# A change to a kernel

A Trainium2 kernel in Tile for eight cores. Each change is traced through the code before it is run; then its result is given, and at the end why.

## The inputs

From the reference program:

~~~python
kernel_name = 'mk_macaron_d1_jaxref_r4_c7fbf4'
~~~

The reference program's inputs, by name, type and shape, before any split over the cores:

~~~text
L0_attn_hidden_states: bfloat16 [8, 512, 256]
L0_attn_Wq: bfloat16 [256, 256]
L0_attn_bq: bfloat16 [256]
L0_attn_Wk: bfloat16 [256, 256]
L0_attn_bk: bfloat16 [256]
L0_attn_Wv: bfloat16 [256, 256]
L0_attn_bv: bfloat16 [256]
L0_ffn_gamma1: bfloat16 [256]
L0_ffn_Wq: bfloat16 [256, 256]
L0_ffn_bq: bfloat16 [256]
L0_ffn_Wdown: bfloat16 [256, 64]
L0_ffn_bdown: bfloat16 [64]
L0_ffn_Wup: bfloat16 [64, 512]
L0_ffn_bup: bfloat16 [512]
L0_ffn_Wo: bfloat16 [256, 256]
L0_ffn_bo: bfloat16 [256]
L0_ffn_gamma2: bfloat16 [256]
L0_ffn_Wg: bfloat16 [256, 8]
L0_ffn_bg: bfloat16 [8]
L0_ffn_We: bfloat16 [8, 256, 256]
~~~

## The kernel

This version passes the check below.

~~~python
import random
import contextlib
import ml_dtypes
import numpy as np
from concourse import bass, mybir
BF = mybir.dt.bfloat16
F32 = mybir.dt.float32
ALU = mybir.AluOpType
AF = mybir.ActivationFunctionType
AX = mybir.AxisListType
def input_shard_spec():
    return {"L0_attn_hidden_states": (("core_a", "core_b", "hbm"), None, None)}
def kernel(tc, ins, outs):
    nc = tc.nc
    out = outs[0]
    x_in = ins["L0_attn_hidden_states"]
    pe, dve, act, pool, sp = nc.tensor, nc.vector, nc.scalar, nc.gpsimd, nc.sync
    bf = ml_dtypes.bfloat16
    part = np.arange(128)
    par = np.stack([(part // 32) % 2 == q for q in range(2)], 1)
    cst = np.concatenate([np.eye(128), -np.eye(128), par], 1).astype(bf)
    cst_d = nc.inline_tensor(cst, "c_cst")
    col = np.arange(512)
    mask_a = np.stack([((part // 16) % 2 == r) for r in range(2)])
    mask_b = np.stack([np.where((col // 16) % 2 == r, 0.0, -1e30) for r in range(2)])
    mask_d = nc.inline_tensor(np.concatenate([mask_a, mask_b], 1).astype(bf), "c_mask")
    B1, B2, B3, B4 = (1.5, 3.0, 1.5, 3.0)
    OPT = (0, 1, 0, 1, 2)
    NZ = (0, 0.0)
    PMASK = [(0, 0, 0, 0, 0, 0, 0, 0), (0, 1, 0, 1, 0, 1, 0, 1), (0, 1, 1, 1, 0, 1, 1, 1), (1, 1, 1, 1, 1, 1, 1, 1)][OPT[1]]
    HBENG = [["dve", "dve"], ["dve", "act"], ["act", "act"]][OPT[4]]
    OENG = [{"pool": 0.65}, {"dve": 0.335}][OPT[2]]
    class Bank:
        def __init__(self):
            self.left, self.slot = 0, None
        def f(self, shape=(512,)):
            t = banks[self.slot]
            return t[:] if len(shape) == 1 else t[:].rearrange(
                "p (a b) -> p a b" if len(shape) == 2 else "p (a b c) -> p a b c", **dict(zip("abc", shape)))
        def h(self):
            return bbanks[self.slot][:]
    class Task:
        __slots__ = ("engs", "fn", "deps", "kids", "acq", "uses", "tail", "n", "ready", "end", "eng", "idx", "spare", "nmm", "bias", "prio", "start", "w", "cols", "kw")
    tasks, writer, readers = [], {}, {}
    bias = [0.0]
    release = {}
    def op(engs, fn, r=(), w=(), spare=0, nmm=1, cols=0, kw=1.0):
        t = Task()
        t.engs, t.fn, t.kids, t.n, t.ready, t.idx, t.spare = engs, fn, [], 0, 0.0, len(tasks), spare
        t.nmm, t.bias, t.w, t.cols, t.kw = nmm, bias[0], w, cols, kw
        deps = {}
        for k in r:
            if k in writer:
                deps[writer[k]] = 1
            t.ready = max(t.ready, release.get(k, 0.0)) if not isinstance(k, Bank) else t.ready
        for k in w:
            if k in writer:
                deps[writer[k]] = 1
            for d in readers.get(k, ()):
                deps[d] = 1
        t.deps = list(deps)
        t.uses = {k for k in list(r) + list(w) if isinstance(k, Bank)}
        t.acq = [k for k in t.uses if k.left == 0]
        for k in t.uses:
            k.left += 1
        for k in r:
            readers.setdefault(k, []).append(t)
        for k in w:
            writer[k] = t
            readers[k] = []
        for d in t.deps:
            d.kids.append(t)
        tasks.append(t)
        return t
    def lat(a, b):
        return 0.19 if a != b else (0.02 if a == "pe" else 0.13)
    def run():
        rng = random.Random(NZ[0])
        for t in reversed(tasks):
            c = min(t.engs.values())
            t.tail = c + max([0.19 + k.tail for k in t.kids], default=0.0)
            t.prio = t.tail + t.bias + (rng.gauss(0.0, NZ[1]) if NZ[1] else 0.0)
        names = ["pe", "dve", "act", "pool"]
        free = dict.fromkeys(names, 0.0)
        slots = [(0.0, k) for k in range(8)]
        pend = {t: len(t.deps) for t in tasks}
        avail = [t for t in tasks if not t.deps]
        now, order, done = 0.0, [], 0
        tick, seen, warm = 1.64, 0.0, 0
        slot, block = 62, 0.0
        def at(t, e):
            return max([t.ready] + [d.end + lat(d.eng, e) for d in t.deps])
        while done < len(tasks):
            nxt, hit = [], False
            nfree = sum(1 for f, _ in slots if f <= now)
            for e in names:
                if free[e] > now:
                    nxt.append(free[e])
                    continue
                best = None
                for t in avail:
                    if e not in t.engs:
                        continue
                    a = at(t, e)
                    if a > now:
                        nxt.append(a)
                        continue
                    if t.acq and nfree < len(t.acq) + t.spare:
                        continue
                    mine = now + t.engs[e]
                    if any(max(free[o], at(t, o), now) + c < mine - 1e-9 for o, c in t.engs.items() if o != e):
                        nxt.extend(max(free[o], at(t, o)) for o in t.engs if o != e)
                        continue
                    if best is None or t.prio > best.prio:
                        best = t
                if best is None:
                    continue
                t = best
                hit = True
                t.eng, t.end = e, now + t.engs[e]
                t.start = now
                if e == "pe":
                    while now >= tick:
                        warm = (warm + 1) if seen >= 3060 else 0
                        tick, seen = tick + 3.4133, 0.0
                    seen += t.cols * t.kw
                    if t.cols:
                        t.end = now + t.engs[e] - t.cols / 1200 + t.cols / (1200 if not warm else 2400 if warm == 1 else 1950)
                        free[e] = t.end
                    for _ in range(2 * t.nmm):
                        slot += 1
                        if slot % 256 == 0:
                            here = now + t.engs[e] * _ / (2 * t.nmm)
                            wait = max(0.0, block + 3.65 - here)
                            block = here + wait
                            t.end += wait
                    free[e] = t.end
                free[e] = t.end
                avail.remove(t)
                done += 1
                slots.sort()
                for b in t.acq:
                    b.slot = slots.pop(0)[1]
                nfree -= len(t.acq)
                for b in t.uses:
                    b.left -= 1
                    if b.left == 0:
                        slots.append((t.end + 0.2, b.slot))
                order.append(t)
                for k in t.kids:
                    pend[k] -= 1
                    if pend[k] == 0:
                        avail.append(k)
                        nxt.append(at(k, e))
            if not hit:
                nxt.extend(f for f, _ in slots)
                now = min(x for x in nxt if x > now)
        with tc.manual_schedule():
            for t in order:
                t.fn(t.eng)
    with contextlib.ExitStack() as stack:
        cp = stack.enter_context(tc.sbuf_pool(name="const", bufs=1))
        x0 = cp.tile([128, 4, 256], BF, name="x0")
        xv = x_in.rearrange("o (i p) d -> p (o i) d", p=128)
        act.dma_start(out=x0[:, 0, :], in_=xv[:, 0, :])
        def wload(name, shape, src, eng):
            t = cp.tile(shape, BF, name=name)
            eng.dma_start(out=t[:], in_=src)
            return t
        I = lambda n: ins["L0_" + n]
        row = lambda n: I(n).rearrange("(o n) -> o n", o=1)
        chunk = lambda n: I(n).rearrange("(c p) n -> p c n", p=128)
        colv = lambda n: I(n).rearrange("(c p) -> p c", p=128)
        cst_t = wload("cst", [128, 258], cst_d[:, :], sp)
        ident, nident, mkb = cst_t[:, 0:128], cst_t[:, 128:256], cst_t[:, 256:258]
        act.dma_start(out=x0[:, 1:4, :], in_=xv[:, 1:4, :])
        act.preload_act_table_set("natural_log_exp_and_others")
        g1b = wload("g1b", [128, 2], colv("ffn_gamma1"), sp)
        Wd = wload("Wd", [128, 2, 64], chunk("ffn_Wdown"), sp)
        Wq = wload("Wq", [128, 2, 256], chunk("ffn_Wq"), pool)
        bd = wload("bd", [64, 1], I("ffn_bdown").rearrange("(p o) -> p o", o=1), pool)
        Wu = cp.tile([65, 512], BF, name="Wu")
        sp.dma_start(out=Wu[0:64], in_=I("ffn_Wup")[:, :])
        sp.dma_start(out=Wu[64:65], in_=row("ffn_bup"))
        bq = wload("bq", [1, 256], row("ffn_bq"), sp)
        msk = wload("msk", [2, 640], mask_d[:, :], sp)
        mA, mB = msk[:, 0:128], msk[:, 128:640]
        bo = cp.tile([128, 256], BF, name="bo")
        pool.dma_start(out=bo[:], in_=row("ffn_bo").to_broadcast([128, 256]))
        Wo = wload("Wo", [128, 2, 256], chunk("ffn_Wo"), sp)
        g2b = wload("g2b", [128, 2], colv("ffn_gamma2"), sp)
        Wg = wload("Wg", [128, 2, 8], chunk("ffn_Wg"), sp)
        bg = wload("bg", [1, 8], row("ffn_bg"), sp)
        We = cp.tile([128, 8, 2, 256], BF, name="We")
        for e in range(8):
            sp.dma_start(out=We[:, e], in_=I("ffn_We")[e].rearrange("(c p) n -> p c n", p=128))
        aWq = wload("aWq", [128, 2, 256], chunk("attn_Wq"), sp)
        aWk = wload("aWk", [128, 2, 256], chunk("attn_Wk"), sp)
        aWv = wload("aWv", [128, 2, 256], chunk("attn_Wv"), sp)
        abq = wload("abq", [128, 2], colv("attn_bq"), sp)
        abk = wload("abk", [128, 2], colv("attn_bk"), sp)
        abv = wload("abv", [1, 256], row("attn_bv"), sp)
        ones = cp.tile([128, 128], BF, name="ones")
        dve.memset(ones[:], 1.0)
        eps = cp.tile([128, 3], F32, name="eps")
        for k, v in enumerate((1e-11, 1e-5, 1e-6)):
            dve.memset(eps[:, k:k + 1], v)
        e11, e5, e6 = (eps[:, k:k + 1] for k in range(3))
        hdTs, VTs, qps = [], [], []
        for s in range(4):
            t = cp.tile([65, 128], BF, name=f"hdT{s}")
            dve.memset(t[64:65, :], 1.0)
            hdTs.append(t)
            t = cp.tile([128, 8, 32, 2], BF, name=f"qp{s}")
            dve.memset(t[:, :, 16:32, :], 0.0)
            qps.append(t)
        for s in range(4):
            t = cp.tile([128, 16, 48], BF, name=f"VT{s}")
            pool.memset(t[:, :, 32:48], 1.0)
            VTs.append(t)
        pp = stack.enter_context(tc.psum_pool(name="ps", bufs=1))
        banks = [pp.tile([128, 512], F32, name=f"bank{k}") for k in range(8)]
        bbanks = [b[:].bitcast(BF) for b in banks]
        def f32(name, src, key, at, eng="dve"):
            t = cp.tile(list(src.shape), F32, name=name)
            release[key + "b"] = at
            op({eng: 0.1}, lambda e: (dve if e == "dve" else pool).tensor_copy(out=t[:], in_=src), [key + "b"], [key])
            return t
        release.update({("x0", 0): 2.3, ("x0", 1): 3.4, ("x0", 2): 3.4, ("x0", 3): 3.4, "cst": 3.0, "Wdb": 4.3, "Wqb": 4.6, "Wu": 5.8,
                        "bq": 6.5, "msk": 7.2, "bo": 6.5, "Wo": 8.0, "Wgb": 9.5, "Web": 16.0, "aW": 18.5})
        g1 = f32("g1", g1b[:], "g1", 3.6)
        for c in range(2):
            op({"dve": 0.1}, lambda e, c=c: dve.tensor_scalar(out=Wd[:, c, :], in0=Wd[:, c, :], scalar1=g1[:, c:c + 1], scalar2=None, op0=ALU.mult), ["g1", "Wdb"], ["Wd" + "01"[c]])
        for c in range(2):
            op({"dve": 0.15}, lambda e, c=c: dve.tensor_scalar(out=Wq[:, c, :], in0=Wq[:, c, :], scalar1=g1[:, c:c + 1], scalar2=None, op0=ALU.mult), ["g1", "Wqb"], ["Wq" + "01"[c]])
        bdf = f32("bdf", bd[:], "bdf", 5.2)
        g2 = f32("g2", g2b[:], "g2", 9.0, "pool")
        for c in range(2):
            op({"pool": 0.15}, lambda e, c=c: pool.tensor_scalar(out=Wg[:, c, :], in0=Wg[:, c, :], scalar1=g2[:, c:c + 1], scalar2=0.0, op0=ALU.mult, op1=ALU.add), ["g2", "Wgb"], ["Wg" + "01"[c]])
        for ex in range(8):
            for c in range(2):
                op({"pool": 0.53}, lambda e, ex=ex, c=c: pool.tensor_scalar(out=We[:, ex, c, :], in0=We[:, ex, c, :], scalar1=g2[:, c:c + 1], scalar2=0.0, op0=ALU.mult, op1=ALU.add), ["g2", "Web"], [("We", ex, c)])
        mk = f32("mk", mkb, "mk", 3.2, "pool")
        abqf = f32("abqf", abq[:], "abqf", 19.5, "pool")
        abkf = f32("abkf", abk[:], "abkf", 19.5, "pool")
        mbq = cp.tile([128, 2, 2], F32, name="mbq")
        for c in range(2):
            op({"pool": 0.2}, lambda e, c=c: pool.tensor_tensor(out=mbq[:, :, c], in0=mk[:], in1=abqf[:, c:c + 1].to_broadcast([128, 2]), op=ALU.mult), ["mk", "abqf"], [("mbq", c)])
        def wide(t):
            v = t[:]
            while len(v.shape) > 2:
                v = v.rearrange("p a b c -> p (a b c)" if len(v.shape) == 4 else "p a b -> p (a b)")
            return v.bitcast(mybir.dt.uint32)
        E_ = {"dve": dve, "act": act, "pool": pool}
        def copy(e, out, in_):
            (act.copy if e == "act" else E_[e].tensor_copy)(out=out, in_=in_)
        def scale(e, out, in_, s):
            if e == "act":
                act.activation(out=out, in_=in_, func=AF.Copy, scale=s)
            else:
                E_[e].tensor_scalar(out=out, in0=in_, scalar1=s, scalar2=None, op0=ALU.mult)
        tiles = {}
        def T(name, i, shape, dt=BF):
            if (name, i) not in tiles:
                tiles[name, i] = cp.tile(shape, dt, name=f"{name}_{i}")
            return tiles[name, i]
        def stats(xt, kx, i):
            st, mv = T("st", i, [128, 6], F32), T("mv", i, [128, 2], F32)
            op({"dve": 0.335}, lambda e: dve.bn_stats(out=st[:], in_=xt[:, i, :]), [kx], [("st", i)])
            op({"dve": 0.075}, lambda e: dve.bn_aggr(out=mv[:], in_=st[:]), [("st", i)], [("mv", i)])
            return mv
        def rsqrt(i, name, src, ksrc, **kw):
            t, r = T(name + "l", i, [128, 1], F32), T(name, i, [128, 1], F32)
            op({"act": 0.19}, lambda e: act.activation(out=t[:], in_=src, func=AF.Ln, **kw), [ksrc], [(name + "l", i)])
            op({"act": 0.1}, lambda e: act.activation(out=r[:], in_=t[:], func=AF.Exp, scale=-0.5), [(name + "l", i)], [(name, i)])
            return r
        def norm(xt, kx, i, mv, r, kr, hb, eng):
            if eng == "dve":
                op({"dve": 0.32}, lambda e: dve.tensor_scalar(out=hb[:], in0=xt[:, i, :], scalar1=mv[:, 0:1], scalar2=r[:], op0=ALU.subtract, op1=ALU.mult), [kx, ("mv", i), kr], [("hb", i)])
            else:
                nb = T("nb", i, [128, 1], F32)
                op({"dve": 0.07}, lambda e: dve.scalar_tensor_tensor(out=nb[:], in0=mv[:, 0:1], scalar=-1.0, in1=r[:], op0=ALU.mult, op1=ALU.mult), [("mv", i), kr], [("nb", i)])
                op({"act": 0.4}, lambda e: act.activation(out=hb[:], in_=xt[:, i, :], func=AF.Identity, scale=r[:], bias=nb[:]), [kx, ("nb", i), kr], [("hb", i)])
        def transpose_in(hb, khb, i, name):
            hT = T(name, i, [128, 2, 128])
            ps = Bank()
            def tr(e):
                for c in range(2):
                    pe.transpose(ps.h()[:, 128 * c:128 * c + 128], hb[:, 128 * c:128 * c + 128], ident)
            op({"pe": 0.215}, tr, [khb, "cst"], [ps], nmm=2, cols=256, kw=1.0)
            op({"act": 0.28, "dve": 0.2}, lambda e: copy(e, hT[:].rearrange("p c n -> p (c n)"), ps.h()[:, 0:256]), [ps], [(name, i)])
            return hT
        def ffn(xt, nx, xo, no, i):
            kx = (nx, i)
            K = lambda n: (n, i)
            W = lambda name, shape, dt=BF: T(name, i, shape, dt)
            hdT, VT, qp = hdTs[i], VTs[i], qps[i]
            mv = stats(xt, kx, i)
            rsc = rsqrt(i, "rsc", mv[:, 1:2], K("mv"), scale=1.0 + 1e-6, bias=e11)
            hb = W("hb", [128, 256])
            norm(xt, kx, i, mv, rsc, K("rsc"), hb, HBENG[0])
            hT = transpose_in(hb, K("hb"), i, "hT")
            pd, pq, pk = Bank(), Bank(), Bank()
            def f_hd(e):
                for c in range(2):
                    pe.matmul(pd.f()[0:64, 0:128], lhsT=Wd[:, c, :], rhs=hT[:, c, :], start=c == 0, stop=c == 1)
            op({"pe": 0.22}, f_hd, [K("hT"), "Wd0", "Wd1"], [pd], nmm=2, cols=256, kw=1.0)
            op({"act": 0.25}, lambda e: act.activation(out=hdT[0:64, :], in_=pd.f()[0:64, 0:128], func=AF.Identity, bias=bdf[:, 0:1]), [pd, "bdf"], [K("hdT")])
            def f_q(e):
                for c in range(2):
                    pe.matmul(pq.f()[:, 0:256], lhsT=hT[:, c, :], rhs=Wq[:, c, :], start=False, stop=c == 1)
            op({"pe": 0.2}, lambda e: pe.matmul(pq.f()[:, 0:256], lhsT=ones[0:1, :], rhs=bq[0:1, :], start=True, stop=False), ["bq", K("hb")], [pq], cols=256, kw=0.01)
            op({"pe": 0.43}, f_q, [K("hT"), "Wq0", "Wq1"], [pq], nmm=2, cols=512, kw=1.0)
            op({"act": 0.28, "dve": 0.335}, lambda e: copy(e, qp[:, :, 0:16, :].rearrange("p y d q -> p y q d"), pq.f((16, 2, 16))[:, 0:8]), [pq], [K("qp")])
            op({"pe": 0.43}, lambda e: pe.matmul(pk.f(), lhsT=hdT[:], rhs=Wu[:], start=True, stop=True), [K("hdT"), "Wu"], [pk], cols=512, kw=0.5)
            kv = W("kv", [128, 8, 32, 2])
            op({"act": 0.48, "dve": 0.6}, lambda e: copy(e, kv[:].rearrange("p y d q -> p y q d"), pk.f((8, 2, 32))), [pk], [K("kv")])
            qT, kvT = W("qT", [128, 32, 16]), W("kvT", [128, 32, 16])
            op({"dve": 0.33}, lambda e: dve.transpose(out=wide(qT).rearrange("p (t y) -> p y t", y=8), in_=wide(qp).rearrange("p (y d) -> p y d", d=32)), [K("qp")], [K("qT")])
            op({"dve": 0.33}, lambda e: dve.transpose(out=wide(kvT).rearrange("p (t y) -> p y t", y=8), in_=wide(kv).rearrange("p (y d) -> p y d", d=32)), [K("kv")], [K("kvT")])
            S = Bank()
            op({"pe": 0.43}, lambda e: pe.matmul(S.f((16, 32)), lhsT=mA, rhs=mB.rearrange("p (n c) -> p n c", c=32), start=True, stop=False, skip_group_check=True), ["msk", K("qp")], [S], cols=512, kw=0.02)
            def f_s(e):
                sf = S.f((16, 32))
                for pr in range(16):
                    for b in range(4):
                        r = slice(32 * b, 32 * b + 16)
                        pe.matmul(sf[32 * b:32 * b + 32, pr, :], lhsT=qT[r, 2 * pr:2 * pr + 2, :], rhs=kvT[r, 2 * pr:2 * pr + 2, :], start=False, stop=False, skip_group_check=True)
            op({"pe": 0.5}, f_s, [K("qT"), K("kvT")], [S], nmm=64, cols=0, kw=1.0)
            mx = W("mx", [128, 16])
            op({"dve": 0.6}, lambda e: dve.tensor_reduce(out=mx[:], in_=S.f((16, 32)), axis=AX.X, op=ALU.max), [S], [K("mx")])
            op({"dve": 0.6}, lambda e: dve.transpose(out=VT[:, :, 0:32], in_=kvT[:].rearrange("p t h -> p (t h)")), [K("kvT")], [K("VT")])
            op({"pe": 0.43}, lambda e: pe.matmul(S.f((16, 32)), lhsT=nident, rhs=mx[:].unsqueeze(2).to_broadcast([128, 16, 32]), start=False, stop=True, skip_group_check=True), [K("mx")], [S], cols=512)
            Ex, ET = W("E", [128, 8, 32, 2]), W("ET", [128, 8, 32, 2])
            op({"act": 0.48}, lambda e: act.activation(out=Ex[:].rearrange("p y c q -> p y q c"), in_=S.f((8, 2, 32)), func=AF.Exp, scale=0.25), [S], [K("E")])
            op({"dve": 0.33}, lambda e: dve.transpose(out=wide(ET), in_=wide(Ex)), [K("E")], [K("ET")])
            PO = Bank()
            def f_av(e):
                po = PO.f((16, 32))
                for pr in range(16):
                    for b in range(4):
                        r = slice(32 * b, 32 * b + 32)
                        pe.matmul(po[r, pr, :], lhsT=VT[r, pr, 16:48], rhs=ET[r, pr // 2, :, pr % 2], start=pr == 0, stop=True, skip_group_check=True)
            op({"pe": 0.5}, f_av, [K("VT"), K("ET")], [PO], nmm=64, cols=0, kw=1.0)
            Ot, rc, Os = W("Ot", [128, 16, 32], F32), W("rc", [128, 16], F32), W("Os", [128, 256])
            op({"dve": 0.6}, lambda e: dve.transpose(out=Ot[:], in_=PO.f((32, 16)).rearrange("p t h -> p h t")), [PO], [K("Ot")])
            op({"dve": 0.165}, lambda e: dve.reciprocal(out=rc[:], in_=Ot[:, :, 16]), [K("Ot")], [K("rc")])
            op(OENG, lambda e: E_[e].tensor_tensor(out=Os[:].rearrange("p (h d) -> p h d", d=16), in0=Ot[:, :, 0:16], in1=rc[:].unsqueeze(2).to_broadcast([128, 16, 16]), op=ALU.mult), [K("Ot"), K("rc")], [K("Os")])
            OsT = transpose_in(Os, K("Os"), i, "OsT")
            rs = rsqrt(i, "rs", mv[:, 1:2], K("mv"), bias=e5)
            nm, u = W("nm", [128, 1], F32), W("u", [128, 256], F32)
            op({"pool": 0.23}, lambda e: pool.tensor_scalar(out=nm[:], in0=mv[:, 0:1], scalar1=rs[:], scalar2=-1.0, op0=ALU.mult, op1=ALU.mult), [K("mv"), K("rs")], [K("nm")])
            op({"pool": 0.53}, lambda e: pool.tensor_scalar(out=u[:], in0=xt[:, i, :], scalar1=rs[:], scalar2=nm[:], op0=ALU.mult, op1=ALU.add), [kx, K("nm"), K("rs")], [K("u")])
            op({"pool": 0.65}, lambda e: pool.tensor_tensor(out=u[:], in0=u[:], in1=bo[:], op=ALU.add), ["bo", K("u")], [K("u")])
            PY = Bank()
            def f_wo(e):
                for c in range(2):
                    pe.matmul(PY.f()[:, 0:256], lhsT=OsT[:, c, :], rhs=Wo[:, c, :], start=c == 0, stop=c == 1)
            op({"pe": 0.43}, f_wo, [K("OsT"), "Wo"], [PY], nmm=2, cols=512, kw=1.0)
            x1, ss, junk = W("x1", [128, 256], F32), W("ss", [128, 1], F32), W("junk", [128, 256])
            op({"dve": 0.335}, lambda e: dve.tensor_tensor(out=x1[:], in0=PY.f()[:, 0:256], in1=u[:], op=ALU.add), [PY, K("u")], [K("x1")])
            op({"act": 0.4}, lambda e: act.activation(out=junk[:], in_=x1[:], func=AF.Square, accum_out=ss[:]), [K("x1")], [K("ss"), K("junk")])
            r2 = rsqrt(i, "r2", ss[:], K("ss"), scale=1.0 / 256, bias=e6)
            h2 = W("h2", [128, 256])
            op({"act": 0.4, "dve": 0.32}, lambda e: scale(e, h2[:], x1[:], r2[:]), [K("x1"), K("r2")], [K("h2")])
            z = W("z", [128, 256], F32)
            op({"pool": 0.4}, lambda e: pool.tensor_scalar(out=z[:], in0=x1[:], scalar1=0.5, scalar2=0.0, op0=ALU.mult, op1=ALU.add), [K("x1")], [K("z")])
            op({"pool": 0.65}, lambda e: pool.tensor_tensor(out=z[:], in0=z[:], in1=xt[:, i, :], op=ALU.add), [kx, K("z")], [K("z")])
            h2T = transpose_in(h2, K("h2"), i, "h2T")
            pg = Bank()
            def f_g(e):
                p = pg.f()[:, 0:8]
                for c in range(2):
                    pe.matmul(p, lhsT=h2T[:, c, :], rhs=Wg[:, c, :], start=c == 0, stop=False)
                pe.matmul(p, lhsT=ones[0:1, :], rhs=bg[0:1, :], start=False, stop=True)
            op({"pe": 0.2}, f_g, [K("h2T"), "Wg0", "Wg1"], [pg], nmm=3, cols=0, kw=1.0)
            gm, ge, gs, gt = W("gm", [128, 1], F32), W("ge", [128, 8], F32), W("gs", [128, 1], F32), W("gt", [128, 8])
            op({"dve": 0.075}, lambda e: dve.tensor_reduce(out=gm[:], in_=pg.f()[:, 0:8], axis=AX.X, op=ALU.max, negate=True), [pg], [K("gm")])
            op({"act": 0.2}, lambda e: act.activation(out=ge[:], in_=pg.f()[:, 0:8], func=AF.Exp, bias=gm[:], accum_out=gs[:]), [pg, K("gm")], [K("ge"), K("gs")])
            op({"dve": 0.08}, lambda e: dve.reciprocal(out=gs[:], in_=gs[:]), [K("gs")], [K("gs")])
            op({"dve": 0.13}, lambda e: dve.tensor_scalar(out=gt[:], in0=ge[:], scalar1=gs[:], scalar2=None, op0=ALU.mult), [K("ge"), K("gs")], [K("gt")])
            gB, PM = Bank(), Bank()
            hg = W("hg", [128, 8, 2, 128])
            def f_gb(e):
                for ex in range(8):
                    pe.transpose(gB.h()[:, 128 * ex:128 * ex + 128], gt[:, ex:ex + 1].to_broadcast([128, 128]), ident)
            op({"pe": 0.86}, f_gb, [K("gt")], [gB], nmm=8, cols=1024, kw=1.0)
            for q in range(4):
                es = slice(2 * q, 2 * q + 2)
                def f_hg(e, q=q, es=es):
                    g = gB.h()[:, 256 * q:256 * q + 256].rearrange("p (a n) -> p a n", a=2)
                    dve.tensor_tensor(out=hg[:, es], in0=h2T[:].unsqueeze(1).to_broadcast([128, 2, 2, 128]), in1=g.unsqueeze(2).to_broadcast([128, 2, 2, 128]), op=ALU.mult)
                def f_m(e, q=q):
                    for ex in range(2 * q, 2 * q + 2):
                        for c in range(2):
                            pe.matmul(PM.f()[:, 0:256], lhsT=hg[:, ex, c, :], rhs=We[:, ex, c, :], start=(ex == 0 and c == 0), stop=(ex == 7 and c == 1))
                op({"dve": 0.335}, f_hg, [gB, K("h2T")], [("hg", i, q)])
                op({"pe": 0.86}, f_m, [("hg", i, q)] + [("We", x, c) for x in range(2 * q, 2 * q + 2) for c in range(2)], [PM], nmm=4, cols=1024, kw=1.0)
            op({"dve": 0.335}, lambda e: dve.scalar_tensor_tensor(out=xo[:, i, :], in0=PM.f()[:, 0:256], scalar=0.5, in1=z[:], op0=ALU.mult, op1=ALU.add), [PM, K("z")], [(no, i)])
        qm = cp.tile([128, 2, 2, 512], BF, name="qm")
        kT = cp.tile([128, 2, 512], BF, name="kT")
        va = cp.tile([128, 4, 256], BF, name="va")
        Pr = cp.tile([128, 4, 4, 8, 128], BF, name="Pr")
        def attn_in(xt, nx, i):
            n0 = 128 * i
            K = lambda n: (n, i)
            kx = (nx, i)
            mv = stats(xt, kx, i)
            rs = rsqrt(i, "rs", mv[:, 1:2], K("mv"), bias=e5)
            hb = T("hb", i, [128, 256])
            norm(xt, kx, i, mv, rs, K("rs"), hb, HBENG[1])
            hT = transpose_in(hb, K("hb"), i, "hT")
            pqk, pv = [Bank(), Bank()], Bank()
            for qk, W in ((0, aWq), (1, aWk)):
                def f_qk(e, qk=qk, W=W):
                    p = pqk[qk].f((4, 128))
                    for c2 in range(2):
                        for c in range(2):
                            pe.matmul(p[:, c2], lhsT=W[:, c, 128 * c2:128 * c2 + 128], rhs=hT[:, c, :], start=c == 0, stop=c == 1, skip_group_check=True)
                op({"pe": 0.35}, f_qk, [K("hT"), "aW"], [pqk[qk]], nmm=4, cols=512)
            for par in range(2):
                def f_qm(e, par=par):
                    dve.scalar_tensor_tensor(out=qm[:, par, :, n0:n0 + 128], in0=pqk[0].f((4, 128))[:, 0:2], scalar=mk[:, par:par + 1], in1=mbq[:, par].unsqueeze(2).to_broadcast([128, 2, 128]), op0=ALU.mult, op1=ALU.add)
                op({"dve": 0.335}, f_qm, [pqk[0], "mk", ("mbq", 0), ("mbq", 1)], [("qm", i, par)])
            for c2 in range(2):
                op({"act": 0.25}, lambda e, c2=c2: act.activation(out=kT[:, c2, n0:n0 + 128], in_=pqk[1].f((4, 128))[:, c2], func=AF.Identity, bias=abkf[:, c2:c2 + 1]), [pqk[1], "abkf"], [("kT", i, c2)])
            def f_v(e):
                p = pv.f()[:, 0:256]
                for c in range(2):
                    pe.matmul(p, lhsT=hT[:, c, :], rhs=aWv[:, c, :], start=c == 0, stop=False)
                pe.matmul(p, lhsT=ones[0:1, :], rhs=abv[0:1, :], start=False, stop=True)
            op({"pe": 0.64}, f_v, [K("hT"), "aW"], [pv], nmm=3, cols=770, kw=0.7)
            op({"act": 0.28, "dve": 0.335}, lambda e: copy(e, va[:, i, :], pv.f()[:, 0:256]), [pv], [K("va")])
        nu = [0]
        def unit(mt, nt):
            s = nu[0] % 4
            nu[0] += 1
            K = lambda n: (n, s)
            U = [Bank(), Bank()]
            def f_u(e):
                for c in range(2):
                    for par in range(2):
                        for r in range(2):
                            pe.matmul(U[r].f((4, 128))[:, 2 * c + par, :], lhsT=kT[64 * r:64 * r + 64, c, 128 * mt:128 * mt + 128],
                                      rhs=qm[64 * r:64 * r + 64, par, c, 128 * nt:128 * nt + 128], start=(c == 0 and par == 0), stop=False, skip_group_check=True)
            op({"pe": 0.43}, f_u, [("kT", mt, 0), ("kT", mt, 1)] + [("qm", nt, p) for p in range(2)], U, spare=OPT[3], nmm=8, cols=512)
            sb, m1, m3 = T("sb", s, [128, 4, 128]), T("m1", s, [128, 4, 128]), T("m3", s, [128, 128])
            E = T("Ea", s, [128, 8, 128])
            ls, r_ = T("ls", s, [128, 128], F32), T("ra", s, [128, 128])
            op({"act": 0.48, "dve": 0.6}, lambda e: copy(e, sb[:].rearrange("p g n -> p (g n)"), U[1].f()), [U[1]], [K("sb")])
            if nu[0] % 4 < OPT[0]:
                sa = T("sa", s, [128, 4, 128])
                op({"act": 0.48, "dve": 0.6}, lambda e: copy(e, sa[:].rearrange("p g n -> p (g n)"), U[0].f()), [U[0]], [K("sa")])
                op({"dve": 0.335}, lambda e: dve.tensor_tensor(out=m1[:], in0=sa[:], in1=sb[:], op=ALU.max), [K("sa"), K("sb")], [K("m1")])
            else:
                op({"dve": 0.6}, lambda e: dve.tensor_tensor(out=m1[:], in0=U[0].f((4, 128)), in1=sb[:], op=ALU.max), [U[0], K("sb")], [K("m1")])
            op({"dve": 0.2}, lambda e: dve.tensor_tensor(out=m1[:, 0:2], in0=m1[:, 0:2], in1=m1[:, 2:4], op=ALU.max), [K("m1")], [K("m1")])
            op({"dve": 0.13}, lambda e: dve.tensor_tensor(out=m3[:], in0=m1[:, 0], in1=m1[:, 1], op=ALU.max), [K("m1")], [K("m3")])
            for r in range(2):
                op({"pe": 0.43}, lambda e, r=r: pe.matmul(U[r].f((4, 128)), lhsT=nident, rhs=m3[:].unsqueeze(1).to_broadcast([128, 4, 128]), start=False, stop=True, skip_group_check=True), [K("m3")], [U[r]], cols=512)
                op({"act": 0.48}, lambda e, r=r: act.activation(out=E[:, 4 * r:4 * r + 4], in_=U[r].f((4, 128)), func=AF.Exp, scale=1.0 / 16), [U[r]], [("Ea", s, r)])
            for r in range(2):
                def f_sum(e, r=r):
                    for g in range(4 * r, 4 * r + 4):
                        pe.matmul(U[0].f()[:, 0:128], lhsT=ident, rhs=E[:, g, :], start=g == 0, stop=g == 7, skip_group_check=True)
                op({"pe": 0.43}, f_sum, [("Ea", s, r)], [U[0]], nmm=4, cols=512, kw=1.0)
            op({"act": 0.16}, lambda e: act.activation(out=ls[:], in_=U[0].f()[:, 0:128], func=AF.Ln), [U[0]], [K("ls")])
            op({"act": 0.2}, lambda e: act.activation(out=r_[:], in_=ls[:], func=AF.Exp, scale=-1.0), [K("ls")], [K("ra")])
            for r in range(2):
                op([{"dve": 0.335}, {"pool": 1.15}][PMASK[2 * (s % 4) + r]], lambda e, r=r: E_[e].tensor_tensor(out=Pr[:, mt, nt, 4 * r:4 * r + 4], in0=E[:, 4 * r:4 * r + 4], in1=r_[:].unsqueeze(1).to_broadcast([128, 4, 128]), op=ALU.mult), [("Ea", s, r), K("ra")], [("Pr", mt, nt, r)])
        def ctx(xt, nx, xo, no, nt):
            ps = Bank()
            def f_c(e):
                for r in range(2):
                    for c in range(2):
                        for par in range(2):
                            g = 4 * c + 2 * r + par
                            for mt in range(4):
                                pe.matmul(ps.f()[:, 32 * g:32 * g + 32], lhsT=Pr[:, mt, nt, 4 * r + 2 * c + par, :], rhs=va[:, mt, 32 * g:32 * g + 32], start=mt == 0, stop=mt == 3, skip_group_check=True)
            op({"pe": 0.86}, f_c, [("Pr", m, nt, r) for m in range(4) for r in range(2)] + [("va", m) for m in range(4)], [ps], nmm=32, cols=200, kw=4)
            op({"dve": 0.335}, lambda e: dve.tensor_tensor(out=xo[:, nt, :], in0=ps.f()[:, 0:256], in1=xt[:, nt, :], op=ALU.add), [ps, (nx, nt)], [(no, nt)])
        xa = cp.tile([128, 4, 256], F32, name="xa")
        xb = cp.tile([128, 4, 256], F32, name="xb")
        xc = cp.tile([128, 4, 256], BF, name="xc")
        for i in range(4):
            bias[0] = B1 * (3 - i)
            ffn(x0, "x0", xa, "xa", i)
            attn_in(xa, "xa", i)
        for m, n in [(0, 0), (1, 0), (0, 1), (1, 1), (2, 0), (2, 1), (0, 2), (1, 2), (2, 2), (3, 0), (3, 1), (3, 2), (0, 3), (1, 3), (2, 3), (3, 3)]:
            bias[0] = B2 * (3 - n) + B3 * (3 - m)
            unit(m, n)
        for n in range(4):
            bias[0] = B4 * (3 - n)
            ctx(xa, "xa", xb, "xb", n)
            ffn(xb, "xb", xc, "xc", n)
        run()
        every = cp.tile([128, 4, 8, 256], BF, name="every")
        ov = out.rearrange("r (i p) d -> p i r d", p=128)
        with tc.collective(replica_groups=[list(range(8))], shared_outs=[every[:]], sems=4) as cc:
            incs = []
            for i in range(4):
                incs.append(cc.remote_dma_broadcast_einops(every[:, i], xc[:, i, :], remote_sem=cc.sems[i], repeat="R p f -> S p R f"))
            for i in range(4):
                cc.wait_inc(cc.sems[i], incs[i], acquire=[every[:, i]])
        for i in range(4):
            for k, eng in ((0, sp), (1, act)):
                eng.dma_start(out=ov[:, i, 4 * k:4 * k + 4, :], in_=every[:, i, 4 * k:4 * k + 4, :])
~~~

## The check

Each version is built for the chip and then run in the instruction-level simulator with its race detector on. The run must end, and the outputs must be finite and agree with the reference within bounds. A version can fail by a data race, a semaphore race, a deadlock, NaN or inf, wrong values, a read of memory that it has not written, or a refusal by the build. The simulator fills memory that was never written with NaN and refuses most reads of bytes that still belong to an earlier tile. Tile gives a tile its slot at its first write; tiles of one tag take their slots in the order in which the code first writes them, while other ready work may be reordered; a deadlock over slots is found when the kernel is built. The race detector takes semaphore waits and drains, with what follows from them, as order. Queue order serves between TensorE's matmuls and transposes, except in the row-tile case below; on another engine it does not order a compute instruction's write after an earlier compute instruction's read, whatever the distance. It also counts as data races, when nothing orders them, two engines on one PSUM bank and 32-partition quadrant, reads included; two matmuls from different row tiles of one tiling mode into one bank and quadrant; and two Pool instructions in which different Q7 cores both read or both write the same 16 partitions, the cores being counted from each operand's start partition. A wait on an engine's compute instruction covers its earlier compute instructions. Most reads of SBUF or PSUM bytes last written under another tensor's name are refused, padding included.

## Change 1, to the kernel above

~~~diff
--- before.py
+++ after.py
@@ -24,8 +24,9 @@
     mask_a = np.stack([((part // 16) % 2 == r) for r in range(2)])
     mask_b = np.stack([np.where((col // 16) % 2 == r, 0.0, -1e30) for r in range(2)])
     mask_d = nc.inline_tensor(np.concatenate([mask_a, mask_b], 1).astype(bf), "c_mask")
-    B1, B2, B3, B4 = (1.5, 3.0, 1.5, 3.0)
-    OPT = (0, 1, 0, 1, 2)
+    RC = (1 + 1e-6) ** -0.5
+    B1, B2, B3, B4 = (0, 3, 1.5, 0)
+    OPT = (0, 2, 0, 1, 0)
     NZ = (0, 0.0)
     PMASK = [(0, 0, 0, 0, 0, 0, 0, 0), (0, 1, 0, 1, 0, 1, 0, 1), (0, 1, 1, 1, 0, 1, 1, 1), (1, 1, 1, 1, 1, 1, 1, 1)][OPT[1]]
     HBENG = [["dve", "dve"], ["dve", "act"], ["act", "act"]][OPT[4]]
@@ -190,7 +191,8 @@
         Wo = wload("Wo", [128, 2, 256], chunk("ffn_Wo"), sp)
         g2b = wload("g2b", [128, 2], colv("ffn_gamma2"), sp)
         Wg = wload("Wg", [128, 2, 8], chunk("ffn_Wg"), sp)
-        bg = wload("bg", [1, 8], row("ffn_bg"), sp)
+        bgB = cp.tile([128, 8], BF, name="bgB")
+        sp.dma_start(out=bgB[:], in_=row("ffn_bg").to_broadcast([128, 8]))
         We = cp.tile([128, 8, 2, 256], BF, name="We")
         for e in range(8):
             sp.dma_start(out=We[:, e], in_=I("ffn_We")[e].rearrange("(c p) n -> p c n", p=128))
@@ -202,10 +204,6 @@
         abv = wload("abv", [1, 256], row("attn_bv"), sp)
         ones = cp.tile([128, 128], BF, name="ones")
         dve.memset(ones[:], 1.0)
-        eps = cp.tile([128, 3], F32, name="eps")
-        for k, v in enumerate((1e-11, 1e-5, 1e-6)):
-            dve.memset(eps[:, k:k + 1], v)
-        e11, e5, e6 = (eps[:, k:k + 1] for k in range(3))
         hdTs, VTs, qps = [], [], []
         for s in range(4):
             t = cp.tile([65, 128], BF, name=f"hdT{s}")
@@ -227,16 +225,16 @@
             op({eng: 0.1}, lambda e: (dve if e == "dve" else pool).tensor_copy(out=t[:], in_=src), [key + "b"], [key])
             return t
         release.update({("x0", 0): 2.3, ("x0", 1): 3.4, ("x0", 2): 3.4, ("x0", 3): 3.4, "cst": 3.0, "Wdb": 4.3, "Wqb": 4.6, "Wu": 5.8,
-                        "bq": 6.5, "msk": 7.2, "bo": 6.5, "Wo": 8.0, "Wgb": 9.5, "Web": 16.0, "aW": 18.5})
+                        "bq": 6.5, "msk": 7.2, "bo": 6.5, "Wo": 8.0, "Wgb": 9.5, "bgB": 9.5, "Web": 16.0, "aW": 18.5})
         g1 = f32("g1", g1b[:], "g1", 3.6)
         for c in range(2):
-            op({"dve": 0.1}, lambda e, c=c: dve.tensor_scalar(out=Wd[:, c, :], in0=Wd[:, c, :], scalar1=g1[:, c:c + 1], scalar2=None, op0=ALU.mult), ["g1", "Wdb"], ["Wd" + "01"[c]])
+            op({"dve": 0.1}, lambda e, c=c: dve.tensor_scalar(out=Wd[:, c, :], in0=Wd[:, c, :], scalar1=g1[:, c:c + 1], scalar2=RC, op0=ALU.mult, op1=ALU.mult), ["g1", "Wdb"], ["Wd" + "01"[c]])
         for c in range(2):
-            op({"dve": 0.15}, lambda e, c=c: dve.tensor_scalar(out=Wq[:, c, :], in0=Wq[:, c, :], scalar1=g1[:, c:c + 1], scalar2=None, op0=ALU.mult), ["g1", "Wqb"], ["Wq" + "01"[c]])
+            op({"dve": 0.15}, lambda e, c=c: dve.tensor_scalar(out=Wq[:, c, :], in0=Wq[:, c, :], scalar1=g1[:, c:c + 1], scalar2=RC, op0=ALU.mult, op1=ALU.mult), ["g1", "Wqb"], ["Wq" + "01"[c]])
         bdf = f32("bdf", bd[:], "bdf", 5.2)
         g2 = f32("g2", g2b[:], "g2", 9.0, "pool")
         for c in range(2):
-            op({"pool": 0.15}, lambda e, c=c: pool.tensor_scalar(out=Wg[:, c, :], in0=Wg[:, c, :], scalar1=g2[:, c:c + 1], scalar2=0.0, op0=ALU.mult, op1=ALU.add), ["g2", "Wgb"], ["Wg" + "01"[c]])
+            op({"pool": 0.15}, lambda e, c=c: pool.tensor_scalar(out=Wg[:, c, :], in0=Wg[:, c, :], scalar1=g2[:, c:c + 1], scalar2=16.0, op0=ALU.mult, op1=ALU.mult), ["g2", "Wgb"], ["Wg" + "01"[c]])
         for ex in range(8):
             for c in range(2):
                 op({"pool": 0.53}, lambda e, ex=ex, c=c: pool.tensor_scalar(out=We[:, ex, c, :], in0=We[:, ex, c, :], scalar1=g2[:, c:c + 1], scalar2=0.0, op0=ALU.mult, op1=ALU.add), ["g2", "Web"], [("We", ex, c)])
@@ -269,10 +267,9 @@
             op({"dve": 0.335}, lambda e: dve.bn_stats(out=st[:], in_=xt[:, i, :]), [kx], [("st", i)])
             op({"dve": 0.075}, lambda e: dve.bn_aggr(out=mv[:], in_=st[:]), [("st", i)], [("mv", i)])
             return mv
-        def rsqrt(i, name, src, ksrc, **kw):
-            t, r = T(name + "l", i, [128, 1], F32), T(name, i, [128, 1], F32)
-            op({"act": 0.19}, lambda e: act.activation(out=t[:], in_=src, func=AF.Ln, **kw), [ksrc], [(name + "l", i)])
-            op({"act": 0.1}, lambda e: act.activation(out=r[:], in_=t[:], func=AF.Exp, scale=-0.5), [(name + "l", i)], [(name, i)])
+        def rsqrt(i, name, src, ksrc, eps):
+            r = T(name, i, [128, 1], F32)
+            op({"pool": 0.15}, lambda e: pool.tensor_scalar(out=r[:], in0=src, scalar1=eps, scalar2=-0.5, op0=ALU.add, op1=ALU.pow), [ksrc], [(name, i)])
             return r
         def norm(xt, kx, i, mv, r, kr, hb, eng):
             if eng == "dve":
@@ -296,7 +293,7 @@
             W = lambda name, shape, dt=BF: T(name, i, shape, dt)
             hdT, VT, qp = hdTs[i], VTs[i], qps[i]
             mv = stats(xt, kx, i)
-            rsc = rsqrt(i, "rsc", mv[:, 1:2], K("mv"), scale=1.0 + 1e-6, bias=e11)
+            rsc = rsqrt(i, "rsc", mv[:, 1:2], K("mv"), RC * RC * 1e-11)
             hb = W("hb", [128, 256])
             norm(xt, kx, i, mv, rsc, K("rsc"), hb, HBENG[0])
             hT = transpose_in(hb, K("hb"), i, "hT")
@@ -342,12 +339,13 @@
                         r = slice(32 * b, 32 * b + 32)
                         pe.matmul(po[r, pr, :], lhsT=VT[r, pr, 16:48], rhs=ET[r, pr // 2, :, pr % 2], start=pr == 0, stop=True, skip_group_check=True)
             op({"pe": 0.5}, f_av, [K("VT"), K("ET")], [PO], nmm=64, cols=0, kw=1.0)
-            Ot, rc, Os = W("Ot", [128, 16, 32], F32), W("rc", [128, 16], F32), W("Os", [128, 256])
+            Ot, Os = W("Ot", [128, 16, 32], F32), W("Os", [128, 256])
             op({"dve": 0.6}, lambda e: dve.transpose(out=Ot[:], in_=PO.f((32, 16)).rearrange("p t h -> p h t")), [PO], [K("Ot")])
+            rc = W("rc", [128, 16], F32)
             op({"dve": 0.165}, lambda e: dve.reciprocal(out=rc[:], in_=Ot[:, :, 16]), [K("Ot")], [K("rc")])
             op(OENG, lambda e: E_[e].tensor_tensor(out=Os[:].rearrange("p (h d) -> p h d", d=16), in0=Ot[:, :, 0:16], in1=rc[:].unsqueeze(2).to_broadcast([128, 16, 16]), op=ALU.mult), [K("Ot"), K("rc")], [K("Os")])
             OsT = transpose_in(Os, K("Os"), i, "OsT")
-            rs = rsqrt(i, "rs", mv[:, 1:2], K("mv"), bias=e5)
+            rs = rsqrt(i, "rs", mv[:, 1:2], K("mv"), 1e-5)
             nm, u = W("nm", [128, 1], F32), W("u", [128, 256], F32)
             op({"pool": 0.23}, lambda e: pool.tensor_scalar(out=nm[:], in0=mv[:, 0:1], scalar1=rs[:], scalar2=-1.0, op0=ALU.mult, op1=ALU.mult), [K("mv"), K("rs")], [K("nm")])
             op({"pool": 0.53}, lambda e: pool.tensor_scalar(out=u[:], in0=xt[:, i, :], scalar1=rs[:], scalar2=nm[:], op0=ALU.mult, op1=ALU.add), [kx, K("nm"), K("rs")], [K("u")])
@@ -357,46 +355,44 @@
                 for c in range(2):
                     pe.matmul(PY.f()[:, 0:256], lhsT=OsT[:, c, :], rhs=Wo[:, c, :], start=c == 0, stop=c == 1)
             op({"pe": 0.43}, f_wo, [K("OsT"), "Wo"], [PY], nmm=2, cols=512, kw=1.0)
-            x1, ss, junk = W("x1", [128, 256], F32), W("ss", [128, 1], F32), W("junk", [128, 256])
+            x1, ss, junk = W("x1", [128, 256]), W("ss", [128, 1], F32), W("junk", [128, 256])
             op({"dve": 0.335}, lambda e: dve.tensor_tensor(out=x1[:], in0=PY.f()[:, 0:256], in1=u[:], op=ALU.add), [PY, K("u")], [K("x1")])
+            x1T = transpose_in(x1, K("x1"), i, "x1T")
             op({"act": 0.4}, lambda e: act.activation(out=junk[:], in_=x1[:], func=AF.Square, accum_out=ss[:]), [K("x1")], [K("ss"), K("junk")])
-            r2 = rsqrt(i, "r2", ss[:], K("ss"), scale=1.0 / 256, bias=e6)
-            h2 = W("h2", [128, 256])
-            op({"act": 0.4, "dve": 0.32}, lambda e: scale(e, h2[:], x1[:], r2[:]), [K("x1"), K("r2")], [K("h2")])
+            r2 = rsqrt(i, "r2", ss[:], K("ss"), 256e-6)
             z = W("z", [128, 256], F32)
             op({"pool": 0.4}, lambda e: pool.tensor_scalar(out=z[:], in0=x1[:], scalar1=0.5, scalar2=0.0, op0=ALU.mult, op1=ALU.add), [K("x1")], [K("z")])
             op({"pool": 0.65}, lambda e: pool.tensor_tensor(out=z[:], in0=z[:], in1=xt[:, i, :], op=ALU.add), [kx, K("z")], [K("z")])
-            h2T = transpose_in(h2, K("h2"), i, "h2T")
             pg = Bank()
             def f_g(e):
                 p = pg.f()[:, 0:8]
                 for c in range(2):
-                    pe.matmul(p, lhsT=h2T[:, c, :], rhs=Wg[:, c, :], start=c == 0, stop=False)
-                pe.matmul(p, lhsT=ones[0:1, :], rhs=bg[0:1, :], start=False, stop=True)
-            op({"pe": 0.2}, f_g, [K("h2T"), "Wg0", "Wg1"], [pg], nmm=3, cols=0, kw=1.0)
-            gm, ge, gs, gt = W("gm", [128, 1], F32), W("ge", [128, 8], F32), W("gs", [128, 1], F32), W("gt", [128, 8])
-            op({"dve": 0.075}, lambda e: dve.tensor_reduce(out=gm[:], in_=pg.f()[:, 0:8], axis=AX.X, op=ALU.max, negate=True), [pg], [K("gm")])
-            op({"act": 0.2}, lambda e: act.activation(out=ge[:], in_=pg.f()[:, 0:8], func=AF.Exp, bias=gm[:], accum_out=gs[:]), [pg, K("gm")], [K("ge"), K("gs")])
+                    pe.matmul(p, lhsT=x1T[:, c, :], rhs=Wg[:, c, :], start=c == 0, stop=c == 1)
+            op({"pe": 0.13}, f_g, [K("x1T"), "Wg0", "Wg1"], [pg], nmm=2, cols=0, kw=1.0)
+            lg, gm, ge, gs = W("lg", [128, 8], F32), W("gm", [128, 1], F32), W("ge", [128, 8]), W("gs", [128, 1], F32)
+            op({"dve": 0.075}, lambda e: dve.scalar_tensor_tensor(out=lg[:], in0=pg.f()[:, 0:8], scalar=r2[:], in1=bgB[:], op0=ALU.mult, op1=ALU.add), [pg, K("r2"), "bgB"], [K("lg")])
+            op({"dve": 0.075}, lambda e: dve.tensor_reduce(out=gm[:], in_=lg[:], axis=AX.X, op=ALU.max, negate=True), [K("lg")], [K("gm")])
+            op({"act": 0.2}, lambda e: act.activation(out=ge[:], in_=lg[:], func=AF.Exp, bias=gm[:], accum_out=gs[:]), [K("lg"), K("gm")], [K("ge"), K("gs")])
             op({"dve": 0.08}, lambda e: dve.reciprocal(out=gs[:], in_=gs[:]), [K("gs")], [K("gs")])
-            op({"dve": 0.13}, lambda e: dve.tensor_scalar(out=gt[:], in0=ge[:], scalar1=gs[:], scalar2=None, op0=ALU.mult), [K("ge"), K("gs")], [K("gt")])
+            op({"dve": 0.07}, lambda e: dve.tensor_scalar(out=gs[:], in0=gs[:], scalar1=r2[:], scalar2=8.0, op0=ALU.mult, op1=ALU.mult), [K("gs"), K("r2")], [K("gs")])
             gB, PM = Bank(), Bank()
             hg = W("hg", [128, 8, 2, 128])
             def f_gb(e):
                 for ex in range(8):
-                    pe.transpose(gB.h()[:, 128 * ex:128 * ex + 128], gt[:, ex:ex + 1].to_broadcast([128, 128]), ident)
-            op({"pe": 0.86}, f_gb, [K("gt")], [gB], nmm=8, cols=1024, kw=1.0)
+                    pe.transpose(gB.h()[:, 128 * ex:128 * ex + 128], ge[:, ex:ex + 1].to_broadcast([128, 128]), ident)
+            op({"pe": 0.86}, f_gb, [K("ge")], [gB], nmm=8, cols=1024, kw=1.0)
             for q in range(4):
                 es = slice(2 * q, 2 * q + 2)
                 def f_hg(e, q=q, es=es):
                     g = gB.h()[:, 256 * q:256 * q + 256].rearrange("p (a n) -> p a n", a=2)
-                    dve.tensor_tensor(out=hg[:, es], in0=h2T[:].unsqueeze(1).to_broadcast([128, 2, 2, 128]), in1=g.unsqueeze(2).to_broadcast([128, 2, 2, 128]), op=ALU.mult)
+                    dve.tensor_tensor(out=hg[:, es], in0=x1T[:].unsqueeze(1).to_broadcast([128, 2, 2, 128]), in1=g.unsqueeze(2).to_broadcast([128, 2, 2, 128]), op=ALU.mult)
                 def f_m(e, q=q):
                     for ex in range(2 * q, 2 * q + 2):
                         for c in range(2):
                             pe.matmul(PM.f()[:, 0:256], lhsT=hg[:, ex, c, :], rhs=We[:, ex, c, :], start=(ex == 0 and c == 0), stop=(ex == 7 and c == 1))
-                op({"dve": 0.335}, f_hg, [gB, K("h2T")], [("hg", i, q)])
+                op({"dve": 0.335}, f_hg, [gB, K("x1T")], [("hg", i, q)])
                 op({"pe": 0.86}, f_m, [("hg", i, q)] + [("We", x, c) for x in range(2 * q, 2 * q + 2) for c in range(2)], [PM], nmm=4, cols=1024, kw=1.0)
-            op({"dve": 0.335}, lambda e: dve.scalar_tensor_tensor(out=xo[:, i, :], in0=PM.f()[:, 0:256], scalar=0.5, in1=z[:], op0=ALU.mult, op1=ALU.add), [PM, K("z")], [(no, i)])
+            op({"dve": 0.335}, lambda e: dve.scalar_tensor_tensor(out=xo[:, i, :], in0=PM.f()[:, 0:256], scalar=gs[:], in1=z[:], op0=ALU.mult, op1=ALU.add), [PM, K("z"), K("gs")], [(no, i)])
         qm = cp.tile([128, 2, 2, 512], BF, name="qm")
         kT = cp.tile([128, 2, 512], BF, name="kT")
         va = cp.tile([128, 4, 256], BF, name="va")
@@ -406,7 +402,7 @@
             K = lambda n: (n, i)
             kx = (nx, i)
             mv = stats(xt, kx, i)
-            rs = rsqrt(i, "rs", mv[:, 1:2], K("mv"), bias=e5)
+            rs = rsqrt(i, "rs", mv[:, 1:2], K("mv"), 1e-5)
             hb = T("hb", i, [128, 256])
             norm(xt, kx, i, mv, rs, K("rs"), hb, HBENG[1])
             hT = transpose_in(hb, K("hb"), i, "hT")
~~~

### Trace

**Step 1. The hunks in order.**
- `RC` is added. `B1..B4` become (0, 3, 1.5, 0). `OPT` becomes (0, 2, 0, 1, 0), which selects another `PMASK` row and `HBENG = ["dve","dve"]`.
- `bg` [1,8] becomes `bgB` [128,8], filled by a broadcast DMA. The `eps` tile goes. `release` gains "bgB".
- `Wd` and `Wq` are scaled by `g1*RC`, `Wg` by `g2*16`.
- `rsqrt` is now one Pool `tensor_scalar` with add and pow. Its calls take an eps number.
- `rc` is requested two lines later.
- `x1` becomes BF and is transposed to `x1T`. `h2` and `h2T` go. `f_g` loses its K=1 bias matmul.
- `lg` is added, `ge` becomes BF, `gt` goes. `gs` gets an in-place scale and replaces 0.5 in the last operation.

**Step 2. Option indices.** `OPT[1]=2` gives (0,1,1,1,0,1,1,1), eight entries, indexed by `2*(s%4)+r` up to 7. Index 1 is Pool with cost 1.15, and `E_[e]` holds "pool". `OPT[4]=0` gives dve for both norms, so the ACT branch with `nb` is never built. `OPT[2]=0` still yields {"pool": 0.65}. The `Pr` multiply has only SBUF operands (`E`, `r_`), so Pool may execute it.

**Step 3. Can the new priorities starve the eight banks in `run()`?** If nothing fits, `min(...)` meets an empty list. Which holders need another bank to progress?
- `pq` is taken by the ones matmul after `hb`, while `f_q` needs `hT`, whose transpose takes a bank.
- `S` is taken after `qp`, while `kvT` needs `pk`.

For one `i`, `S` requires `qp`, whose copy is the last use of `pq`, so each `i` has at most one such holder, four in total. The second ffn of the same `i` reuses keys such as `("hb", i)` and starts after the first. The other holders likely drain without a further bank: `gB` through `f_hg`, `PM` through `f_m` fed by an already held `gB`, `U` through its own chain once the unit four before it, which uses the same keys, is through, and `pqk` through `qm` and `kT`. A unit needs 2+1 free banks, which appear as these drain. The schedule therefore likely completes under the new biases.

**Step 4. Task keys.** The first ffn at i=0 writes ("rsc",0), ("rs",0) and ("r2",0), each now in one task. `attn_in` rewrites ("rs",0). Its task depends on the readers recorded for that key (`nm`, `u`), since `op` adds `readers.get(k)`. The intermediate keys "rscl", "rsl" and "r2l" have no reader left. Nothing reads K("h2"), K("h2T") or K("gt"). The emission order respects dataflow, and the semaphores come from the actual accesses.

**Step 5. Who writes `bgB`?** `sp.dma_start(out=bgB[:], in_=row("ffn_bg").to_broadcast([128, 8]))` writes all 128 partitions and 8 columns. `lg` reads exactly `bgB[:]`, a tracked read after the DMA. The source repeats, which a DMA source may do; the destination names each element once. `e11`, `e5` and `e6` appear only in the three calls that were rewritten, so no dangling name remains.

**Step 6. Is the Pool `rsqrt` legal?** It reads `mv[:,1:2]` or `ss[:]` and writes `r`, all F32 [128,1] in SBUF, with both scalars immediates. No PSUM is touched. All operands start at partition 0, so the same Q7 core serves the same partitions throughout. Whether Pool executes `ALU.pow` is something the Trainium skill does not say; this stays a residual build risk. The base is variance plus about 1e-11 or plus 1e-5, or a sum of squares plus 256e-6. It is positive for every row, so no NaN follows.

**Step 7. Does the algebra of rsc hold?** The old form is `((1+1e-6)v + 1e-11)^-0.5`. With RC² = 1/(1+1e-6) it equals `RC*(v + RC²*1e-11)^-0.5`. The new `rsc` is the second factor, and `RC` sits in both `Wd` and `Wq`. The biases `bdf` and `bq` are added outside the scaled product, so they are untouched. `hb` of the first norm feeds only these two weights. `attn_in` computes its own `hb` with `rs`, and `aWq` has no `RC`, correctly.

**Step 8. r2 and the gate.** The new `r2 = (ss + 256e-6)^-0.5`, and 256e-6 = 256·1e-6, so it equals the true value divided by 16. Logits: x1·(16·g2·Wg)·r2 gives h2·g2·Wg, then `bgB` is added. The bias is outside `r2`, as needed. `gm` is the negated maximum of `lg`, and the Exp takes `lg` with the same bias. Output: the old factor is 0.5·(ge/sum)·16·r2, which is 8·r2·ge/sum. The new `gs` is (1/sum)·r2·8, while `ge` goes into `hg`. The factor is per token. `PM` has tokens on partitions, so `scalar=gs[:]` is the right axis.

**Step 9. Transposes.** `x1` is BF [128,256], matching `ident` and the bf16 bank view. `transpose_in` writes columns 0..255 with unit step and an even count, so the pairs are aligned words. That meets the warning in "PSUM — Partial Sum Buffer" about 2-byte transposes. `ge` is now BF, and eight transposes of 128 columns fill 1024 bf16, which is one bank. Keeping `ge` F32 would have mismatched `ident`; the changed `W("ge", [128, 8])` avoids that.

**Step 10. `gs` on DVE.** ACT writes it by `accum_out`; DVE takes the reciprocal in place, scales it in place, and reads it in the final operation. Same-engine read-after-write needs a semaphore, as "VectorE: DVE Perf Modes" says. These are tracked tile accesses, so waits are generated. The task keys ["gs"] to ["gs"] also keep the order. The last operation lists K("gs"). The next ffn's `accum_out` into gs_i follows all of these readers.

**Step 11. Operand rules.** `lg` takes in0 from PSUM, in1 from SBUF and its pointer scalar from SBUF: one PSUM tensor input. `f_hg` has `x1T` in SBUF and `g` in PSUM. The final operation has `PM` in PSUM and `z` in SBUF. All start in quadrant 0. The Square and Exp outputs are BF with F32 accumulators, so no low-precision sum arises. In `tensor_scalar(scalar1=g1[...], scalar2=RC)` a pointer and an immediate are mixed, both fp32.

**Step 12. `pg` bank.** The group is now start at c=0 and stop at c=1 on columns 0..7. Only DVE reads it, through `lg`; the former ACT read is gone. Row-tile hazards: `f_u` puts r=0 and r=1 into separate banks. `f_s` and `f_av` stay on the diagonal of quadrants. A bank is taken by another task only after its holder's readers, and the fixed bank tiles carry those dependencies.

**Step 13. Precision.** `x1` in bf16 costs about 2^-9 relative in `z` and in the gate. `h2` was already bf16 and the output is bf16, so the extra error is of the same size. `hg` holds ge·x1 with ge ≤ 1, so overflow is absent. The row sum uses fp32 exponentials against bf16 `ge`, a rounding-level difference.

**Step 14. Space.** Per `i`, `x1` falls by 512 bytes, `h2` (512) goes, and `x1T` replaces `h2T`. `lg` adds 32 bytes. Use shrinks.

**Step 15. Forecast.** No fault was found. The riskiest new access is the final read of the rescaled `gs`, closed by `[PM, K("z"), K("gs")]` and the factor `scalar2=8.0`. What remains is Pool's support for pow and the looser bf16 `x1`. A pass is expected.

Verdict before the run: it passes the check (chance of passing: 87 in 100).

### Result

The version was refused by the build.

~~~text
AssertionError: tensor_scalar on nc.gpsimd: op0=add and op1=pow must each be one of bypass, add, subtract, mult, max, min, is_equal, is_gt, is_ge, is_le, is_lt, the Pool engine's TENSOR_SCALAR op set (neuron-cc: NCC_IXCG966 "Instruction engine check failed (Pool)"; a bit-vector op pair is a Vector-engine-only form there, NCC_IBIR766). not_equal and the bit-vector ops run on nc.vector.tensor_scalar; divide, pow, mod and abs_max on neither engine's tensor_scalar
~~~

## Trying a fix

The message refuses a `tensor_scalar` on `nc.gpsimd` with op0=add and op1=pow: pow is outside the Pool engine's TENSOR_SCALAR op set, and neither engine's `tensor_scalar` has it. The only such line is the one the change put into `rsqrt`, `scalar1=eps, scalar2=-0.5, op0=ALU.add, op1=ALU.pow`. Its four calls (rsc, rs twice, r2) all pass through it. Step 6 left this open as a risk. Moving the line to `dve` would meet the same refusal. The repair must supply (src + eps)^-0.5 by supported means: Ln with the eps as bias, then Exp with scale -0.5, both on ACT, as the version before the change did. The three new eps numbers go into a [128, 3] F32 tile, so the calls and the folded factors `RC`, 16 and 8 stay. The change's other Pool `tensor_scalar` line, for `Wg`, uses mult twice, which is allowed.

~~~diff
--- before.py
+++ after.py
@@ -205,4 +205,8 @@
         ones = cp.tile([128, 128], BF, name="ones")
         dve.memset(ones[:], 1.0)
+        EPS = (RC * RC * 1e-11, 1e-5, 256e-6)
+        epst = cp.tile([128, 3], F32, name="epst")
+        for k, v in enumerate(EPS):
+            dve.memset(epst[:, k:k + 1], v)
         hdTs, VTs, qps = [], [], []
         for s in range(4):
@@ -269,6 +273,8 @@
             return mv
         def rsqrt(i, name, src, ksrc, eps):
-            r = T(name, i, [128, 1], F32)
-            op({"pool": 0.15}, lambda e: pool.tensor_scalar(out=r[:], in0=src, scalar1=eps, scalar2=-0.5, op0=ALU.add, op1=ALU.pow), [ksrc], [(name, i)])
+            t, r = T(name + "l", i, [128, 1], F32), T(name, i, [128, 1], F32)
+            k = EPS.index(eps)
+            op({"act": 0.19}, lambda e: act.activation(out=t[:], in_=src, func=AF.Ln, bias=epst[:, k:k + 1]), [ksrc], [(name + "l", i)])
+            op({"act": 0.1}, lambda e: act.activation(out=r[:], in_=t[:], func=AF.Exp, scale=-0.5), [(name + "l", i)], [(name, i)])
             return r
         def norm(xt, kx, i, mv, r, kr, hb, eng):
~~~

No pow remains, and Ln and Exp belong to the preloaded table set. Each number passed as `eps` is the same expression as its entry in `EPS`, so `index` finds it. The new tile takes 12 bytes per partition, and the Ln results 4 bytes each. The scheduler's order shifts, but likely at most four banks wait on another bank. What remains is the bf16 `x1` against the bounds, or a fault that the refusal hid. A pass is likely. Chance of passing: 87 in 100.

The patched version passed the check.

The run confirms that only the `tensor_scalar` with `pow` stood in the way of a pass; its `add` is in the allowed set; the patched version was not run on a chip. The patch cures the fault for the check. It gives up the move of `rsqrt` from ACT to Pool and brings back the Ln/Exp pair and a constants tile. The folded `RC`, 16 and 8, the `x1T` path and the new priorities stay.

## Why change 1 failed

The deciding rule comes from the build's message: both operations of a Pool `tensor_scalar` must be in that instruction's set, and one outside it is enough for a refusal. Before the change `rsqrt` was protected because it used `AF.Ln` and `AF.Exp` on ACT, while Pool's own `tensor_scalar` lines kept to multiply and add.

On a chip. The build refuses this version, so no program exists and nothing reaches a chip.

The trace in hindsight. Step 6 stood at the right line and asked the right question, whether Pool executes `ALU.pow`. It then left this as "a residual build risk" and turned to the sign of the base. Step 15 repeated the doubt and still forecast a pass.

The printed kernel gave a reason to weigh it more. Every Pool `tensor_scalar` in the passing version uses only `mult` and `add`. `ALU.pow` was a new operation on that engine, present in every `rsqrt` call, so a refusal would come on any schedule. That is suggestive, not proof; the operation set itself appears only in the message.

Step 15 also named the rescaled `gs` as the riskiest new access, although its operations, `mult` with a pointer and an immediate, were ordinary. The patched version passed with those lines unchanged.

Step 5 miscounted: `e11`, `e5` and `e6` stood in four rewritten calls, three in `ffn` and one in `attn_in`, not three. All four were rewritten, so its conclusion that no name dangles still holds.

To carry over. When a change moves arithmetic to Pool's `tensor_scalar`, check `op0` and `op1` each against that instruction's allowed set. `pow` is outside it, and is allowed on neither Pool's nor the Vector engine's `tensor_scalar`.
